# A change to a kernel

A Trainium2 kernel in raw Bass. Each change is traced through the code before it is run; then its result is given, and at the end why.

## The inputs

From the reference program:

~~~python
kernel_name = 'mk_adj_ffn_d1_adj_r2_4bbfc5'
~~~

The reference program's inputs, by name, type and shape:

~~~text
x: float32 [10000, 128]
adj: float32 [10000, 10000]
L0_gnn_item_feat: float32 [10000, 128]
L0_gnn_W_item: float32 [128, 128]
L0_gnn_b_item: float32 [128]
L0_gnn_W_user: float32 [128, 128]
L0_gnn_b_user: float32 [128]
L0_ffn_gate_w: float32 [128, 8]
L0_ffn_gate_b: float32 [8]
L0_ffn_w1: float32 [8, 128, 512]
L0_ffn_b1: float32 [8, 512]
L0_ffn_w2: float32 [8, 512, 128]
L0_ffn_b2: float32 [8, 128]
~~~

## The kernel

This version passes the check below. Parts that the changes do not touch are left out, as marked.

~~~python
from contextlib import ExitStack
import concourse.bass as bass
from concourse import mybir
ALU = mybir.AluOpType
ACT = mybir.ActivationFunctionType
AX = mybir.AxisListType
F32 = mybir.dt.float32
F32R = mybir.dt.float32r
U32 = mybir.dt.uint32
HID = 128
USERS = 10000
ITEMS = 10000
TILES = 4
TP = 125
BLOCK = TILES * TP
BLOCKS = USERS // BLOCK
FULL = ITEMS // 128
REM = ITEMS - FULL * 128
CHUNKS = FULL + 1
SIZES = [4] * 19 + [3]
GROUPS = len(SIZES)
FIRST = [sum(SIZES[:g]) for g in range(GROUPS)]
GMAX = max(SIZES)
RAW = 5
HI_RING = 4
LO_RING = 4
PER_RAW = GROUPS // RAW
PEEL = 4
COUNTED = BLOCKS - 3
assert sum(SIZES) == CHUNKS and GMAX <= 4 and BLOCKS * BLOCK == USERS
EXPERTS = 8
FF = 512
FC = FF // 128
CAP = -(-5 * USERS // (4 * EXPERTS))
SLOT_P = 98
UNIT = 4 * SLOT_P
UNITS_E = -(-CAP // UNIT)
SLOTS_E = UNITS_E * UNIT
SLOTS = EXPERTS * SLOTS_E
UNITS = EXPERTS * UNITS_E
RUN = 14
RUNS = SLOTS_E // RUN
EDGE = EXPERTS * RUN
assert SLOTS_E % RUN == 0 and max(RUNS, EDGE) <= TP
BODY = 2 * UNITS_E
LAG_IN, LAG_MID, LAG_Y, LAG_OUT = 1, 2, 3, 5
REC = 132
C_GATE, C_RSTD, C_NB, C_TOK = 128, 129, 130, 131
NO_TOKEN = 16384
BEYOND = 1.0e6
EPS = 1e-5
CLIP = 1.0e4
W2 = FC * HID + FC + 1
COLS = {}
_at = 0
for _name, _n in (("ident", 128), ("tri", TP), ("rev", TILES * EXPERTS), ("tok", 2 * TILES),
                  ("w_user", HID), ("gate_w", EXPERTS), ("gate_b", TILES * EXPERTS),
                  ("run_at", 1), ("run_no", EXPERTS), ("edge_of", EXPERTS),
                  ("starts", RUNS), ("edge_no", 1), ("edge_at", 1), ("b_user", 1)):
    COLS[_name] = (_at, _at + _n)
    _at += _n
NCONST = _at
def build(nc, adj_m, adj_r, items_t, x, consts, item_consts, w1, w2, rec_d, out):
    ctx = ExitStack()
    with ctx:
        def sb(name, shape, dt=F32):
            return ctx.enter_context(nc.sbuf_tensor(name, shape, dt))
        def sem(name):
            return ctx.enter_context(nc.semaphore(name))
        cst = sb("cst", [128, NCONST])
        def const(name, rows=128):
            a, b = COLS[name]
            return cst[0:rows, a:b]
        ident = const("ident")
        h_hi = sb("h_hi", [128, CHUNKS * HID], F32R)
        h_lo = sb("h_lo", [128, CHUNKS * HID], F32R)
        raw = sb("raw", [128, RAW, GMAX * BLOCK])
        a_hi = sb("a_hi", [128, HI_RING, GMAX * BLOCK], F32R)
        a_lo = sb("a_lo", [128, LO_RING, GMAX * BLOCK], F32R)
        early = sb("early", [128, max(3 * GMAX * HID, 2 * FF + 2 * W2)])
        items = early[:, 0:2 * GMAX * HID].rearrange("p (r n) -> p r n", r=2)
        zeros = early[:, 0:RUN * REC]
        h_raw = early[:, 2 * GMAX * HID:3 * GMAX * HID]
        xb = sb("xb", [TP, 2, TILES, HID])
        rows = sb("rows", [TP, TILES, HID])
        colsT = sb("colsT", [128, BLOCK])
        gnn = sb("gnn", [128, BLOCK])
        w_item, b_item = gnn[:, 0:HID], gnn[:, HID:2 * HID]
        rec = sb("rec", [TP, 2, TILES, REC])
        ones = sb("ones", [TP, TP])
        counts = sb("counts", [TP, EXPERTS])
        neghalf = sb("neghalf", [TP, TILES])
        st = sb("st", [TP, TILES, 6])
        mv = sb("mv", [TP, TILES, 2])
        ve = sb("ve", [TP, TILES])
        xst = sb("xst", [TP, TILES, 6])
        xmv = sb("xmv", [TP, TILES, 2])
        xve = sb("xve", [TP, TILES])
        xrs = sb("xrs", [TP, TILES])
        xnb = sb("xnb", [TP, TILES])
        carrier_dve = sb("carrier_dve", [1, 1])
        carrier_pool = sb("carrier_pool", [TP, 3])
        lg = sb("lg", [TP, TILES, EXPERTS])
        lgm = sb("lgm", [TP, TILES, EXPERTS])
        mx = sb("mx", [TP, TILES])
        ex = sb("ex", [TP, TILES, EXPERTS])
        exs = sb("exs", [TP, TILES])
        wmask = sb("wmask", [TP, TILES, EXPERTS])
        best = sb("best", [TP, TILES])
        oh = sb("oh", [TP, TILES, EXPERTS])
        run = sb("run", [TP, TILES, EXPERTS])
        place = sb("place", [TP, TILES, EXPERTS])
        placed = sb("placed", [TP, TILES, EXPERTS])
        pos1 = sb("pos1", [TP, TILES])
        drop = sb("drop", [TP, TILES])
        slotf = sb("slotf", [TP, TILES])
        slot = sb("slot", [TP, 2, TILES], U32)
        tok = sb("tok", [TP, 2, TILES])
        kept_out = sb("kept_out", [TP, 2, TILES], U32)
        over = sb("over", [TP, TILES])
        cut = sb("cut", [TP, EXPERTS])
        used = sb("used", [RUNS, EXPERTS])
        clear_runs = sb("clear_runs", [RUNS, EXPERTS], U32)
        cut_of = sb("cut_of", [EDGE, EXPERTS])
        begun = early[0:EDGE, RUN * REC:RUN * REC + RUNS]
        edge, runs_begun, edge_no, edge_slot, taken = (sb(name, [EDGE, 1]) for name in
                                                       ("edge", "runs_begun", "edge_no", "edge_slot", "taken"))
        clear_edge = sb("clear_edge", [EDGE, 1], U32)
        base = sb("base", [TP, TILES])
        wb1 = early[:, 0:2 * FF].rearrange("p (r n) -> p r n", r=2)
        wb2 = early[:, 2 * FF:2 * FF + 2 * W2].rearrange("p (r n) -> p r n", r=2)
        tail_at = [0]
        rawf = raw[:, :, :].rearrange("p r n -> p (r n)")
        def tail(rows, ring, *shape):
            n = 1
            for s in shape:
                n *= s
            a = tail_at[0]
            tail_at[0] += ring * n
            assert tail_at[0] <= RAW * GMAX * BLOCK
            v = rawf[0:rows, a:a + ring * n]
            if len(shape) == 1:
                return v.rearrange("p (r a) -> p r a", r=ring)
            return v.rearrange("p (r a b) -> p r a b", r=ring, a=shape[0])
        hm = tail(128, 2, FC, UNIT)
        recq = tail(SLOT_P, BODY, 4, REC)
        x2q = tail(SLOT_P, 2, 4, HID)
        x2q_hi, x2q_lo = (t[:, 0, 0:2 * UNIT].rearrange("p (r n) -> p r n", r=2) for t in (a_hi, a_lo))
        w1_hi, w1_lo = (t[:, 1, 0:2 * FF].rearrange("p (r n) -> p r n", r=2) for t in (a_hi, a_lo))
        yT = [t[:, 0:UNIT] for t in (gnn, colsT)]
        y = tail(SLOT_P, 1, 4, HID)
        ypos = xb[0:SLOT_P, 0, :, :].rearrange("p j d -> p (j d)").unsqueeze(1)
        yneg = xb[0:SLOT_P, 1, :, :].rearrange("p j d -> p (j d)").unsqueeze(1)
        ymask = rows[0:SLOT_P, :, :].rearrange("p j d -> p (j d)").unsqueeze(1)
        yout = tail(SLOT_P, 2, 4, HID)
        toki = sb("toki", [SLOT_P, BODY, 4], U32)
        bank = [ctx.enter_context(nc.psum_tensor(f"bank{i}", [128, 512], F32)) for i in range(8)]
        acc = bank[0:2]
        ps_gnn, ps_x, ps_g, ps_h0, ps_h1 = bank[2:7]
        ps_logit = ps_g[0:TP, 0:TILES * EXPERTS].rearrange("p (j e) -> p j e", j=TILES)
        ps_count = bank[7][0:TP, 0:EXPERTS]
        ps_total = bank[7][0:TP, EXPERTS:2 * EXPERTS]
        ps_h = [ps_h0, ps_h1]
        ps_mid, ps_in, ps_y, ps_out = bank[0:4], bank[4], bank[5], bank[6]
        consts_loaded = sem("consts_loaded")
        zeros_set = sem("zeros_set")
        total_done = sem("total_done")
        clear_runs_ready = sem("clear_runs_ready")
        clear_edge_ready = sem("clear_edge_ready")
        runs_cleared = sem("runs_cleared")
        edges_cleared = sem("edges_cleared")
        scattered = [sem(f"scattered{i}") for i in range(2)]
        passed_on = [sem(f"passed_on{i}") for i in range(2)]
        set_up = sem("set_up")
        items_loaded = [sem(f"items_loaded{i}") for i in range(2)]
        h_product = sem("h_product")
        h_biased = sem("h_biased")
        h_hi_ready = sem("h_hi_ready")
        h_lo_ready = sem("h_lo_ready")
        raw_loaded = [sem(f"raw_loaded{i}") for i in range(RAW)]
        hi_ready = sem("hi_ready")
        lo_ready = sem("lo_ready")
        hi_used = sem("hi_used")
        lo_used = sem("lo_used")
        x_loaded = [sem(f"x_loaded{i}") for i in range(2)]
        x_var = sem("x_var")
        x_rstd = sem("x_rstd")
        x_norm = sem("x_norm")
        xl_ready = sem("xl_ready")
        xl_turned = sem("xl_turned")
        xlT_ready = sem("xlT_ready")
        users_done = sem("users_done")
        gnn_ready = sem("gnn_ready")
        gnn_turned = sem("gnn_turned")
        x1_ready = sem("x1_ready")
        var_ready = sem("var_ready")
        rstd_ready = sem("rstd_ready")
        norm_ready = sem("norm_ready")
        x2_ready = sem("x2_ready")
        x2_turned = sem("x2_turned")
        x2T_ready = sem("x2T_ready")
        logits_done = sem("logits_done")
        shifted = sem("shifted")
        exp_done = sem("exp_done")
        run_ready = sem("run_ready")
        count_done = sem("count_done")
        slots_ready = sem("slots_ready")
        dve_chain = sem("dve_chain")
        dve_unused_chain = sem("dve_unused_chain")
        x_chain_done = sem("x_chain_done")
        x1_chain_done = sem("x1_chain_done")
        weights_loaded = [sem(f"weights_loaded{i}") for i in range(2)]
        recq_loaded = [sem(f"recq_loaded{i}") for i in range(BODY)]
        x2q_ready = sem("x2q_ready")
        x2q_turned = sem("x2q_turned")
        x2q_hi_ready = sem("x2q_hi_ready")
        x2q_lo_ready = sem("x2q_lo_ready")
        w1_hi_ready = sem("w1_hi_ready")
        w1_lo_ready = sem("w1_lo_ready")
        mid_done = sem("mid_done")
        hm_ready = sem("hm_ready")
        y_done = sem("y_done")
        yT_ready = sem("yT_ready")
        y_turned = sem("y_turned")
        yout_ready = sem("yout_ready")
        y_gated = sem("y_gated")
        y_parts = sem("y_parts")
# ... lines 228 to 230 left out
            def __init__(self, eng, s, per):
                self.eng, self.s, self.per, self.n, self.base = eng, s, per, 0, 0
            def round(self, r):
                assert self.n in (0, self.per), (self.n, self.per)
                self.n, self.base = 0, r * self.per
            def did(self, ins):
                ins.then_inc(self.s, 1)
                self.n += 1
            def link(self, ins):
                self.did(ins)
                self.eng.wait_ge(self.s, self.base + self.n)
        def blocks(eng, body):
            for i in range(PEEL // 2):
                for q in range(2):
                    body(i, q)
            with eng.Fori(PEEL // 2, BLOCKS // 2 - 1) as i:
                for q in range(2):
                    body(i, q)
            for q in range(2):
                body(BLOCKS // 2 - 1, q)
        def steps(eng, step):
            for k in range(BODY):
                step(0, k, k)
            with eng.Fori(1, UNITS // BODY) as i:
                for k in range(BODY):
                    step(i, k, None)
            for s in range(UNITS, UNITS + LAG_OUT):
                step(s // BODY, s % BODY, s)
        def has(at, lag):
            return at is None or 0 <= at - lag < UNITS
        def group_cols(g):
            return SIZES[g] * BLOCK
        def loads(b, g):
            extra = 1 if g % RAW == (GROUPS - 1) % RAW else 0
            return (b * (PER_RAW + extra) + g // RAW + 1 + (1 if g == GROUPS - 1 else 0)) * 16
        def wait_on_dve(dve, s, n):
            dve.wait_ge(s, n)
            nc.vector.memset(carrier_dve[:, :], 0.0)
        def wait_on_pool(pool, s, n, cell=0):
            pool.wait_ge(s, n)
            return nc.gpsimd.tensor_tensor(carrier_pool[:, cell:cell + 1], ones[:, 0:1], ones[:, 0:1], ALU.add)
        block = ctx.enter_context(nc.Block())
        @block.sync
        def _(sp):
            x_rows = x.rearrange("(r j) d -> r (j d)", j=TILES)
            parts = ((0, 112), (112, TP))
            def load_items(g):
                if g >= 2:
                    sp.wait_ge(h_product, g - 1)
                a = FIRST[g] * 128
                b = min(a + SIZES[g] * 128, ITEMS)
                sp.dma_start(items[:, g % 2, 0:b - a], items_t[:, a:b]).then_inc(items_loaded[g % 2], 16)
            def load_x(i, q):
                b = i * 2 + q
                for lo, hi in parts:
                    sp.dma_start(xb[lo:hi, q, :, :].rearrange("p j d -> p (j d)"),
                                 x_rows[bass.ds(b * TP + lo, hi - lo), :]).then_inc(x_loaded[q], 16)
            def body(i, q):
                b = i * 2 + q
                fixed = isinstance(b, int)
                for g in range(GROUPS):
                    if not fixed or b > 0 or g >= RAW:
                        sp.wait_ge(lo_ready, b * GROUPS + g - RAW + 1)
                    last = g == GROUPS - 1
                    n = (SIZES[g] - last) * BLOCK
                    a = FIRST[g] * BLOCK
                    adj_b = adj_m[b] if fixed else adj_m[bass.ds(b, 1), :, :].rearrange("o p n -> (o p) n")
                    sp.dma_start(raw[:, g % RAW, 0:n], adj_b[:, a:a + n],
                                 max_dma_last_dim=16384).then_inc(raw_loaded[g % RAW], 16)
                    if last:
                        rem_b = adj_r[b] if fixed else adj_r[bass.ds(b, 1), :, :].rearrange("o p n -> (o p) n")
                        sp.dma_start(raw[0:REM, g % RAW, n:n + BLOCK], rem_b).then_inc(raw_loaded[g % RAW], 16)
                    if fixed and b == 0 and g + 2 < GROUPS:
                        load_items(g + 2)
                    if fixed and b == 0 and g == 6:
                        load_x(0, 1)
                    if not fixed or 0 < b < BLOCKS - 1:
                        if g == 14:
                            sp.wait_ge(x1_ready, b)
                            load_x(i + q, 1 - q)
# ... lines 311 to 316 left out
            def load_weights(e, slot_, wait):
                if wait:
                    sp.wait_ge(yT_ready, (e - 1) * UNITS_E)
                w1_e = w1[bass.ds(e, 1), :, :].rearrange("o p n -> (o p) n")
                w2_e = w2[bass.ds(e, 1), :, :].rearrange("o p n -> (o p) n")
                sp.dma_start(wb1[:, slot_, :], w1_e).then_inc(weights_loaded[slot_], 16)
                sp.dma_start(wb2[:, slot_, :], w2_e).then_inc(weights_loaded[slot_], 16)
            rec_units = rec_d.rearrange("(r j) c -> r (j c)", j=4)
            def load_rec(q, k, wait):
                if wait:
                    sp.wait_ge(toki_ready, q - BODY + 1)
                    sp.wait_ge(yout_ready, q - BODY + 1)
                sp.dma_start(recq[:, k, :, :].rearrange("p j c -> p (j c)"),
                             rec_units[bass.ds(q * SLOT_P, SLOT_P), :]).then_inc(recq_loaded[k], 16)
# ... lines 331 to 349 left out
        def _(act):
            act.wait_ge(consts_loaded, 32)
            def h_high(g):
                act.wait_ge(h_biased, g + 1)
                a, n = FIRST[g] * HID, SIZES[g] * HID
                m = n - HID if g == GROUPS - 1 else n
                last = nc.scalar.copy(h_hi[:, a:a + m], h_raw[:, 0:m])
                if m < n:
                    last = nc.scalar.copy(h_hi[0:REM, a + m:a + n], h_raw[0:REM, m:n])
                last.then_inc(h_hi_ready, 1)
            def high(b, g):
                act.wait_ge(raw_loaded[g % RAW], loads(b, g))
                if not isinstance(b, int) or b > 0 or g >= HI_RING:
                    act.wait_ge(hi_used, b * GROUPS + g - HI_RING + 1)
                    act.wait_ge(lo_ready, b * GROUPS + g - HI_RING + 1)
                m = group_cols(g)
                nc.scalar.copy(a_hi[:, g % HI_RING, 0:m], raw[:, g % RAW, 0:m]).then_inc(hi_ready, 1)
            def take_gnn(n, q):
                act.wait_ge(lo_used, (n + 1) * GROUPS)
                if not isinstance(n, int) or n > 0:
                    act.wait_ge(gnn_turned, n)
                nc.scalar.activation(gnn[:, 0:BLOCK], acc[q][:, 0:BLOCK], ACT.Identity,
                                     bias=const("b_user")).then_inc(gnn_ready, 1)
            def normalize_x(b, q):
                act.wait_ge(x_norm, b + 1)
                if not isinstance(b, int) or b > 1:
                    act.wait_ge(x2_turned, b - 1)
                for j in range(TILES):
                    last = nc.scalar.activation(rows[:, j, :], xb[:, q, j, :], ACT.Identity,
                                                scale=xrs[:, j:j + 1], bias=xnb[:, j:j + 1])
                last.then_inc(xl_ready, 1)
            def take_xl(b):
                act.wait_ge(xl_turned, b + 1)
                if not isinstance(b, int) or b > 1:
                    act.wait_ge(logits_done, b - 1)
                nc.scalar.copy(colsT[:, :], ps_x[:, 0:BLOCK]).then_inc(xlT_ready, 1)
            def normalize_x1(n, q):
                act.wait_ge(norm_ready, n + 1)
                if not isinstance(n, int) or n < BLOCKS - 1:
                    act.wait_ge(xl_turned, n + 2)
                for j in range(TILES):
                    last = nc.scalar.activation(rows[:, j, :], rec[:, q, j, 0:HID], ACT.Identity,
                                                scale=rec[:, q, j, C_RSTD:C_RSTD + 1],
                                                bias=rec[:, q, j, C_NB:C_NB + 1])
                last.then_inc(x2_ready, 1)
            def take_x2(n):
                act.wait_ge(x2_turned, n + 1)
                if not isinstance(n, int) or n < BLOCKS - 1:
                    act.wait_ge(users_done, n + 2)
                nc.scalar.copy(colsT[:, :], ps_x[:, 0:BLOCK]).then_inc(x2T_ready, 1)
            def exps(m):
                act.wait_ge(shifted, m + 1)
                nc.scalar.activation(ex[:, :, :], lgm[:, :, :], ACT.Exp).then_inc(exp_done, 1)
            def body(i, q):
                b = i * 2 + q
                fixed = isinstance(b, int)
                for g in range(GROUPS):
                    high(b, g)
                    if fixed and b == 0 and g + 1 < GROUPS:
                        h_high(g + 1)
                    if g == 4 and (not fixed or b > 0):
                        take_gnn(b - 1, 1 - q)
                    if g == 6:
                        normalize_x(b, q)
                    if g == 7 and (not fixed or b > 1):
                        exps(b - 2)
                    if g == 12:
                        take_xl(b)
                    if g == 13 and (not fixed or b > 0):
                        normalize_x1(b - 1, 1 - q)
                    if g == 18 and (not fixed or b > 0):
                        take_x2(b - 1)
# ... lines 422 to 428 left out
            def bias_of(k, lag, col):
                return wb2[:, (k - lag) // UNITS_E % 2, FC * HID + col:FC * HID + col + 1]
# ... lines 431 to 467 left out
        def _(dve):
# ... lines 469 to 475 left out
            def each(t):
                return t[:, :].unsqueeze(2).broadcast_to([TP, TILES, EXPERTS])
            def h_bias(g):
# ... lines 479 to 481 left out
                n = SIZES[g]
                m = n - 1 if g == GROUPS - 1 else n
                last = v.tensor_tensor(h_raw[:, 0:m * HID].rearrange("p (c d) -> p c d", d=HID),
                                       ps_h[g % 2][:, 0:m * HID].rearrange("p (c d) -> p c d", d=HID),
# ... lines 486 to 490 left out
            def h_low(g):
                dve.wait_ge(h_hi_ready, g + 1)
                a, n = FIRST[g] * HID, SIZES[g] * HID
                m = n - HID if g == GROUPS - 1 else n
                last = v.tensor_tensor(h_lo[:, a:a + m], h_raw[:, 0:m], h_hi[:, a:a + m].bitcast(F32), ALU.subtract)
                if m < n:
                    last = v.tensor_tensor(h_lo[0:REM, a + m:a + n], h_raw[0:REM, m:n],
                                           h_hi[0:REM, a + m:a + n].bitcast(F32), ALU.subtract)
                last.then_inc(h_lo_ready, 1)
            def low(b, g):
                dve.wait_ge(hi_ready, b * GROUPS + g + 1)
                if not isinstance(b, int) or b > 0 or g >= LO_RING:
                    dve.wait_ge(lo_used, b * GROUPS + g - LO_RING + 1)
                m = group_cols(g)
                v.tensor_tensor(a_lo[:, g % LO_RING, 0:m], raw[:, g % RAW, 0:m],
                                a_hi[:, g % HI_RING, 0:m].bitcast(F32), ALU.subtract).then_inc(lo_ready, 1)
            def variance(rows_of, stats, means, out_var, own_chain, done):
                for j in range(TILES):
                    last = v.bn_stats(stats[:, j, :], rows_of[:, j, 0:HID])
                own_chain.did(last)
                wait_on_dve(dve, own_chain.s, own_chain.base + own_chain.n)
                for j in range(TILES):
                    last = v.bn_aggr(means[:, j, :], stats[:, j, :])
                own_chain.link(last)
                v.tensor_scalar(out_var[:, :].unsqueeze(2), means[:, :, 1:2], EPS, None,
                                ALU.add).then_inc(done, 1)
            def x_variance(i, q):
                b = i * 2 + q
                x_chain.round(b)
                dve.wait_ge(x_loaded[q], (i + 1) * 32)
                variance(xb[:, q, :, :], xst, xmv, xve, x_chain, x_var)
            def x_offset(b):
                dve.wait_ge(x_rstd, b + 1)
                if not isinstance(b, int) or b > 0:
                    dve.wait_ge(xl_ready, b)
                v.scalar_tensor_tensor(out=xnb[:, :].unsqueeze(2), in0=xmv[:, :, 0:1], scalar=-1.0,
                                       in1=xrs[:, :].unsqueeze(2), op0=ALU.mult,
                                       op1=ALU.mult).then_inc(x_norm, 1)
            def add_x(n, q, pairs):
                x1_chain.round(n)
                dve.wait_ge(gnn_turned, n + 1)
                if not isinstance(n, int) or n > 1:
                    dve.wait_ge(scattered[q], pairs * (TILES * 16))
                    dve.wait_ge(passed_on[q], pairs * (TILES * 16))
                v.scalar_tensor_tensor(out=rec[:, q, :, 0:HID],
                                       in0=ps_gnn[0:TP, :].rearrange("p (j d) -> p j d", j=TILES), scalar=0.0,
                                       in1=xb[:, q, :, :], op0=ALU.max, op1=ALU.add).then_inc(x1_ready, 1)
                dve.wait_ge(x1_ready, n + 1)
                variance(rec[:, q, :, :], st, mv, ve, x1_chain, var_ready)
            def x1_offset(n, q):
                dve.wait_ge(rstd_ready, n + 1)
                v.scalar_tensor_tensor(out=rec[:, q, :, C_NB:C_NB + 1], in0=mv[:, :, 0:1], scalar=-1.0,
                                       in1=rec[:, q, :, C_RSTD:C_RSTD + 1], op0=ALU.mult,
                                       op1=ALU.mult).then_inc(norm_ready, 1)
            def choose(n):
# ... lines 546 to 558 left out
                chain.link(v.tensor_tensor(run[:, 2, :], run[:, 1, :], oh[:, 2, :], ALU.add))
                v.tensor_tensor(run[:, 3, :], run[:, 2, :], oh[:, 3, :], ALU.add).then_inc(run_ready, 1)
            def find_unused():
                dve.wait_ge(total_done, 1)
                unused_chain.round(0)
                unused_chain.link(v.tensor_scalar(cut[:, :], ps_total, float(CAP), None, ALU.min))
                unused_chain.did(v.tensor_scalar(used[:, :], cut[0:RUNS, :], const("run_at", RUNS), BEYOND,
                                                 ALU.is_gt, ALU.mult))
                unused_chain.link(v.tensor_tensor(cut_of[:, :], cut[0:EDGE, :], const("edge_of", EDGE), ALU.mult))
                unused_chain.link(v.tensor_reduce(edge[:, :], cut_of[:, :], AX.X, ALU.add))
                v.tensor_tensor(clear_runs[:, :], used[:, :], const("run_no", RUNS),
                                ALU.add).then_inc(clear_runs_ready, 1)
            def find_edges():
                unused_chain.link(v.tensor_scalar(begun[:, :], const("starts", EDGE), edge[:, :], None, ALU.is_lt))
                unused_chain.link(v.tensor_reduce(runs_begun[:, :], begun[:, :], AX.X, ALU.add))
                unused_chain.did(v.tensor_scalar(edge_no[:, :], runs_begun[:, :], float(RUN), const("edge_no", EDGE),
                                                 ALU.mult, ALU.add))
                unused_chain.link(v.tensor_scalar(edge_slot[:, :], runs_begun[:, :], float(RUN),
                                                  const("edge_at", EDGE), ALU.mult, ALU.add))
                unused_chain.link(v.tensor_tensor(taken[:, :], edge[:, :], edge_no[:, :], ALU.is_gt))
                v.scalar_tensor_tensor(out=clear_edge[:, :], in0=taken[:, :], scalar=BEYOND,
                                       in1=edge_slot[:, :], op0=ALU.mult, op1=ALU.add).then_inc(clear_edge_ready, 1)
            def assign(n, q):
                dve.wait_ge(count_done, n + 1)
                dve.wait_ge(run_ready, n + 1)
                chain.link(v.tensor_tensor(place[:, :, :], run[:, :, :],
                                           ps_count.unsqueeze(1).broadcast_to([TP, TILES, EXPERTS]), ALU.add))
# ... lines 586 to 602 left out
            def body(i, q):
                b = i * 2 + q
                fixed = isinstance(b, int)
                for g in range(GROUPS):
                    low(b, g)
                    if fixed and b == 0 and g + 1 < GROUPS:
                        h_low(g + 1)
                    if fixed and b == 0 and g + 2 < GROUPS:
                        h_bias(g + 2)
                    if g == 1:
                        x_offset(b)
                    if g == 2 and (not fixed or b > 1):
                        choose(b - 2)
                    if g == 7 and (not fixed or b > 1):
                        assign(b - 2, q)
                    if g == 8 and (not fixed or b > 0):
                        add_x(b - 1, 1 - q, i + q - 1)
                    if g == 9 and fixed and b == BLOCKS - 1:
                        find_unused()
                    if g == 10 and (not fixed or b > 0):
                        x1_offset(b - 1, 1 - q)
                    if g == 11 and fixed and b == BLOCKS - 1:
                        find_edges()
                    if g == 19 and (not fixed or b < BLOCKS - 1):
                        x_variance(i + q, 1 - q)
# ... lines 628 to 642 left out
            x1_offset(BLOCKS - 1, 1)
            choose(BLOCKS - 1)
            assign(BLOCKS - 1, 1)
            def step(i, k, at):
                s = i * BODY + k
                if has(at, 0) and k % UNITS_E == 0:
                    e = k // UNITS_E
                    dve.wait_ge(w1_hi_ready, i * 2 + e + 1)
                    v.tensor_tensor(w1_lo[:, e, :], wb1[:, e, :], w1_hi[:, e, :].bitcast(F32),
                                    ALU.subtract).then_inc(w1_lo_ready, 1)
                if has(at, LAG_IN):
                    u = (k - LAG_IN) % 2
                    dve.wait_ge(x2q_hi_ready, s)
                    v.tensor_tensor(x2q_lo[:, u, :], ps_in[:, 0:UNIT], x2q_hi[:, u, :].bitcast(F32),
                                    ALU.subtract).then_inc(x2q_lo_ready, 1)
                if has(at, LAG_OUT):
                    u, r = (k - LAG_OUT) % 2, (k - LAG_OUT) % BODY
                    n = s - LAG_OUT
                    dve.wait_ge(y_turned, n + 1)
                    yf = y[:, 0, :, :].rearrange("p j d -> p (j d)")
                    if at is None or at > LAG_OUT:
                        dve.wait_ge(yout_ready, n)
                    v.tensor_tensor(y[:, 0, :, :], ps_out[0:SLOT_P, :].rearrange("p (j d) -> p j d", j=4),
                                    recq[:, r, :, C_GATE:C_GATE + 1].broadcast_to([SLOT_P, 4, HID]),
                                    ALU.mult).then_inc(y_gated, 1)
                    dve.wait_ge(y_gated, n + 1)
                    v.tensor_scalar(ypos[:, 0, :], yf, 0.0, CLIP, ALU.max, ALU.min)
                    v.tensor_scalar(yneg[:, 0, :], yf, 0.0, -CLIP, ALU.min, ALU.max)
                    v.tensor_scalar(ymask[:, 0, :].bitcast(U32), yf, 0.0, 0.0, ALU.mult,
                                    ALU.not_equal).then_inc(y_parts, 1)
                    dve.wait_ge(y_parts, n * 3 + 1)
                    v.tensor_tensor(ypos[:, 0, :], ypos[:, 0, :], yneg[:, 0, :], ALU.add).then_inc(y_parts, 1)
                    wait_on_dve(dve, y_parts, n * 3 + 2)
                    v.copy_predicated(yf, ymask[:, 0, :].bitcast(U32), ypos[:, 0, :]).then_inc(y_parts, 1)
                    dve.wait_ge(y_parts, n * 3 + 3)
                    if at is None or at - LAG_OUT >= 2:
                        dve.wait_ge(sent[u], (i * (BODY // 2) + (k - LAG_OUT) // 2) * 64)
                    v.tensor_tensor(yout[:, u, :, :], y[:, 0, :, :], recq[:, r, :, 0:HID],
                                    ALU.add).then_inc(yout_ready, 1)
            steps(dve, step)
        @block.gpsimd
        def _(pool):
            p = nc.gpsimd
            def x_scale(b):
                pool.wait_ge(x_var, b + 1)
                if not isinstance(b, int) or b > 0:
                    pool.wait_ge(xl_ready, b)
                p.tensor_tensor(xrs[:, :], xve[:, :], neghalf[:, :], ALU.pow).then_inc(x_rstd, 1)
            def x1_scale(n, q):
                pool.wait_ge(var_ready, n + 1)
                p.tensor_tensor(rec[:, q, :, C_RSTD:C_RSTD + 1], ve[:, :].unsqueeze(2),
                                neghalf[:, :].unsqueeze(2), ALU.pow).then_inc(rstd_ready, 1)
            def scatter(m, q):
                wait_on_pool(pool, slots_ready, m + 1, q)
                for j in range(TILES):
                    p.indirect_dma_start(rec_d, bass.IndirectOffsetOnAxis(ap=slot[:, q, j:j + 1], axis=0),
                                         rec[:, q, j, :], None, bounds_check=SLOTS - 1,
                                         oob_is_err=False).then_inc(scattered[q], 16)
                for j in range(TILES):
                    p.indirect_dma_start(out, bass.IndirectOffsetOnAxis(ap=kept_out[:, q, j:j + 1], axis=0),
                                         rec[:, q, j, 0:HID], None, bounds_check=USERS - 1,
                                         oob_is_err=False).then_inc(passed_on[q], 16)
            def set_zeros():
                pool.wait_ge(h_lo_ready, GROUPS)
                p.memset(zeros[0:TP, :], 0.0).then_inc(zeros_set, 1)
                pool.wait_ge(zeros_set, 1)
            def clear_edges():
                pool.wait_ge(clear_edge_ready, 1)
                p.indirect_dma_start(rec_d, bass.IndirectOffsetOnAxis(ap=clear_edge[:, :], axis=0),
                                     zeros[0:EDGE, 0:REC], None, bounds_check=SLOTS - 1,
                                     oob_is_err=False).then_inc(edges_cleared, 16)
            def clear_slots():
                pool.wait_ge(clear_runs_ready, 1)
                for e in range(EXPERTS):
                    p.indirect_dma_start(rec_d.rearrange("(n r) c -> n (r c)", r=RUN),
                                         bass.IndirectOffsetOnAxis(ap=clear_runs[:, e:e + 1], axis=0),
                                         zeros[0:RUNS, :], None, bounds_check=SLOTS // RUN - 1,
                                         oob_is_err=False).then_inc(runs_cleared, 16)
            def body(i, q):
                b = i * 2 + q
                fixed = isinstance(b, int)
                if not fixed or b > 1:
                    scatter(b - 2, q)
                if not fixed or b > 0:
                    x1_scale(b - 1, 1 - q)
                if fixed and b == BLOCKS - 1:
                    clear_edges()
                    clear_slots()
                if not fixed or b < BLOCKS - 1:
                    x_scale(b + 1)
            pool.wait_ge(set_up, 4)
            x_scale(0)
            body(0, 0)
            set_zeros()
            body(0, 1)
            for i in range(1, PEEL // 2):
                for q in range(2):
                    body(i, q)
            with pool.Fori(PEEL // 2, BLOCKS // 2 - 1) as i:
                for q in range(2):
                    body(i, q)
            for q in range(2):
                body(BLOCKS // 2 - 1, q)
            x1_scale(BLOCKS - 1, 1)
            pool.wait_ge(edges_cleared, 16)
            pool.wait_ge(runs_cleared, EXPERTS * 16)
            scatter(BLOCKS - 2, 0)
            scatter(BLOCKS - 1, 1)
            def step(i, k, at):
                n = i * BODY + (k - LAG_OUT)
                if has(at, LAG_OUT):
                    pool.wait_ge(toki_ready, n + 1)
                    pool.wait_ge(yout_ready, n + 1)
                if has(at, LAG_OUT - 1):
                    r = (k - LAG_OUT + 1) % BODY
                    wait_on_pool(pool, recq_loaded[r], (i + (k - LAG_OUT + 1) // BODY + 1) * 16, 2)
                    p.tensor_scalar(toki[:, r, :].unsqueeze(2), recq[:, r, :, C_TOK:C_TOK + 1],
                                    float(NO_TOKEN), None, ALU.add).then_inc(toki_ready, 1)
                if has(at, LAG_OUT):
                    for j in range(4):
                        p.indirect_dma_start(out, bass.IndirectOffsetOnAxis(
                            ap=toki[:, (k - LAG_OUT) % BODY, j:j + 1], axis=0),
                            yout[:, (k - LAG_OUT) % 2, j, :], None, bounds_check=USERS - 1,
                            oob_is_err=False).then_inc(sent[(k - LAG_OUT) % 2], 16)
            steps(pool, step)
        @block.tensor
        def _(pe):
            def h_chunks(g):
                pe.wait_ge(items_loaded[g % 2], 16 * (g // 2 + 1))
                if g >= 2:
                    pe.wait_ge(h_biased, g - 1)
                for c in range(SIZES[g]):
                    m = REM if FIRST[g] + c == FULL else 128
                    last = nc.tensor.matmul(ps_h[g % 2][0:m, c * HID:(c + 1) * HID],
                                            items[:, g % 2, c * 128:c * 128 + m], w_item,
                                            start=True, stop=True)
                last.then_inc(h_product, 1)
            def high_part(b, q, g):
                fixed = isinstance(b, int)
                if fixed and b == 0:
                    pe.wait_ge(h_hi_ready, g + 1)
                    pe.wait_ge(h_lo_ready, g + 1)
                elif g == 0 and (not fixed or b > 1):
                    pe.wait_ge(gnn_ready, b - 1)
                pe.wait_ge(hi_ready, b * GROUPS + g + 1)
                for c in range(SIZES[g]):
                    m = REM if FIRST[g] + c == FULL else 128
                    k = FIRST[g] + c
                    a = a_hi[0:m, g % HI_RING, c * BLOCK:(c + 1) * BLOCK]
                    nc.tensor.matmul(acc[q][:, 0:BLOCK], h_hi[0:m, k * HID:(k + 1) * HID], a,
                                     start=(k == 0), stop=False)
                    last = nc.tensor.matmul(acc[q][:, 0:BLOCK], h_lo[0:m, k * HID:(k + 1) * HID], a,
                                            start=False, stop=False)
                last.then_inc(hi_used, 1)
            def low_part(b, q, g):
                pe.wait_ge(lo_ready, b * GROUPS + g + 1)
                for c in range(SIZES[g]):
                    m = REM if FIRST[g] + c == FULL else 128
                    k = FIRST[g] + c
                    last = nc.tensor.matmul(acc[q][:, 0:BLOCK], h_hi[0:m, k * HID:(k + 1) * HID],
                                            a_lo[0:m, g % LO_RING, c * BLOCK:(c + 1) * BLOCK],
                                            start=False, stop=(k == CHUNKS - 1))
                last.then_inc(lo_used, 1)
            def turn_x(b):
                pe.wait_ge(xl_ready, b + 1)
                if not isinstance(b, int) or b > 1:
                    pe.wait_ge(x2T_ready, b - 1)
                for j in range(TILES):
                    last = nc.tensor.transpose(ps_x[:, j * TP:(j + 1) * TP], rows[:, j, :], ident[0:TP, 0:TP])
                last.then_inc(xl_turned, 1)
            def users(b, q):
                pe.wait_ge(xlT_ready, b + 1)
                nc.tensor.matmul(acc[q][:, 0:BLOCK], const("w_user"), colsT[:, :], start=False,
                                 stop=False).then_inc(users_done, 1)
            def turn_gnn(n):
                pe.wait_ge(gnn_ready, n + 1)
                if not isinstance(n, int) or n > 0:
                    pe.wait_ge(x1_ready, n)
                for j in range(TILES):
                    last = nc.tensor.transpose(ps_gnn[0:TP, j * HID:(j + 1) * HID], gnn[:, j * TP:(j + 1) * TP],
                                               ident)
                last.then_inc(gnn_turned, 1)
            def turn_x2(n):
                pe.wait_ge(x2_ready, n + 1)
                if not isinstance(n, int) or n < BLOCKS - 1:
                    pe.wait_ge(xlT_ready, n + 2)
                for j in range(TILES):
                    last = nc.tensor.transpose(ps_x[:, j * TP:(j + 1) * TP], rows[:, j, :], ident[0:TP, 0:TP])
                last.then_inc(x2_turned, 1)
            def logits(n):
                pe.wait_ge(x2T_ready, n + 1)
                for j in range(TILES):
                    last = nc.tensor.matmul(ps_logit[:, j, :], colsT[:, j * TP:(j + 1) * TP], const("gate_w"),
                                            start=True, stop=True)
                last.then_inc(logits_done, 1)
            def count(m):
                pe.wait_ge(run_ready, m + 1)
                nc.tensor.matmul(ps_count, const("tri", TP), run[:, 3, :], start=True, stop=False)
                nc.tensor.matmul(ps_count, ones[:, :], counts[:, :], start=False, stop=True).then_inc(count_done, 1)
            def total(m):
                nc.tensor.matmul(ps_total, ones[:, :], run[:, 3, :], start=True, stop=False)
                nc.tensor.matmul(ps_total, ones[:, :], counts[:, :], start=False, stop=True).then_inc(total_done, 1)
            def body(i, q):
                b = i * 2 + q
                fixed = isinstance(b, int)
                for g in range(GROUPS):
                    if fixed and b == 0 and g + 2 < GROUPS:
                        h_chunks(g + 2)
                    high_part(b, q, g)
                    if g > 0:
                        low_part(b, q, g - 1)
                    elif not fixed or b > 0:
                        low_part(b - 1, 1 - q, GROUPS - 1)
                    if g == 4 and (not fixed or b > 1):
                        if fixed and b == BLOCKS - 1:
                            total(b - 2)
                        count(b - 2)
                    if g == 5 and (not fixed or b > 0):
                        turn_gnn(b - 1)
                    if g == 8:
                        turn_x(b)
                    if g == 14:
                        users(b, q)
                    if g == 15 and (not fixed or b > 0):
                        turn_x2(b - 1)
                    if g == 18 and (not fixed or b > 0):
                        logits(b - 1)
            pe.wait_ge(consts_loaded, 32)
            pe.wait_ge(set_up, 4)
            h_chunks(0)
            h_chunks(1)
            blocks(pe, body)
            low_part(BLOCKS - 1, 1, GROUPS - 1)
            count(BLOCKS - 2)
            turn_gnn(BLOCKS - 1)
            turn_x2(BLOCKS - 1)
            logits(BLOCKS - 1)
            count(BLOCKS - 1)
            def step(i, k, at):
                s = i * BODY + k
                if has(at, LAG_IN):
                    pe.wait_ge(x2q_ready, s)
                    if at is None or at > LAG_IN:
                        pe.wait_ge(x2q_lo_ready, s - 1)
                    for j in range(4):
                        last = nc.tensor.transpose(ps_in[:, j * SLOT_P:(j + 1) * SLOT_P],
                                                   x2q[:, (k - LAG_IN) % 2, j, :], ident[0:SLOT_P, 0:SLOT_P])
                    last.then_inc(x2q_turned, 1)
                if has(at, LAG_OUT):
                    pe.wait_ge(yT_ready, s - LAG_OUT + 1)
                    if at is None or at > LAG_OUT:
                        pe.wait_ge(y_gated, s - LAG_OUT)
                    for j in range(4):
                        last = nc.tensor.transpose(ps_out[0:SLOT_P, j * HID:(j + 1) * HID],
                                                   yT[(k - LAG_OUT) % 2][:, j * SLOT_P:(j + 1) * SLOT_P], ident)
                    last.then_inc(y_turned, 1)
                if has(at, LAG_MID):
                    w, u = (k - LAG_MID) // UNITS_E % 2, (k - LAG_MID) % 2
                    pe.wait_ge(w1_lo_ready, i * 2 + (k - LAG_MID) // UNITS_E + 1)
                    pe.wait_ge(x2q_lo_ready, s - 1)
                    for f in range(FC):
                        if at is None or at > LAG_MID:
                            pe.wait_ge(hm_ready, (s - 3) * FC + f + 1)
                        cols = slice(f * 128, (f + 1) * 128)
                        mid = ps_mid[f][:, 0:UNIT]
                        nc.tensor.matmul(mid, w1_hi[:, w, cols], x2q_hi[:, u, :], start=True, stop=False)
                        nc.tensor.matmul(mid, w1_lo[:, w, cols], x2q_hi[:, u, :], start=False, stop=False)
                        nc.tensor.matmul(mid, w1_hi[:, w, cols], x2q_lo[:, u, :], start=False,
                                         stop=True).then_inc(mid_done, 1)
                if has(at, LAG_Y):
                    w = (k - LAG_Y) // UNITS_E % 2
                    pe.wait_ge(weights_loaded[w], (i + (k - LAG_Y) // BODY + 1) * 32)
                    pe.wait_ge(hm_ready, (s - 2) * FC)
                    if at is None or at > LAG_Y:
                        pe.wait_ge(yT_ready, s - 3)
                    for f in range(FC):
                        last = nc.tensor.matmul(ps_y[:, 0:UNIT], wb2[:, w, f * HID:(f + 1) * HID],
                                                hm[:, (k - LAG_Y) % 2, f, :], start=(f == 0), stop=(f == FC - 1))
                    last.then_inc(y_done, 1)
            steps(pe, step)
def kernel(x, adj, L0_gnn_item_feat, L0_gnn_W_item, L0_gnn_b_item, L0_gnn_W_user, L0_gnn_b_user,
           L0_ffn_gate_w, L0_ffn_gate_b, L0_ffn_w1, L0_ffn_b1, L0_ffn_w2, L0_ffn_b2):
    import numpy as np
    import concourse.bacc as bacc
    from concourse.bass_utils import run_bass_kernel_spmd
    adj_t = np.asarray(adj).reshape(BLOCKS, TP, TILES, ITEMS).transpose(0, 3, 2, 1)
    adj_m = np.ascontiguousarray(
        adj_t[:, :FULL * 128].reshape(BLOCKS, FULL, 128, TILES, TP).transpose(0, 2, 1, 3, 4)
    ).reshape(BLOCKS, 128, FULL * BLOCK)
    adj_r = np.ascontiguousarray(adj_t[:, FULL * 128:]).reshape(BLOCKS, REM, BLOCK)
    consts = np.zeros((128, NCONST), np.float32)
    def put(name, a):
        lo, hi = COLS[name]
        consts[:a.shape[0], lo:hi] = a
    q = np.arange(TP)
    put("ident", np.eye(128, dtype=np.float32))
    put("tri", (q[:, None] < q[None, :]).astype(np.float32))
    put("rev", np.tile((EXPERTS - np.arange(EXPERTS)).astype(np.float32), (TP, TILES)))
    tok = q[:, None] * TILES + np.arange(TILES)[None, :] - BLOCK
    put("tok", np.concatenate([tok - NO_TOKEN, tok + BEYOND], axis=1).astype(np.float32))
    put("w_user", np.asarray(L0_gnn_W_user).T)
    put("gate_w", np.asarray(L0_ffn_gate_w))
    put("gate_b", np.tile(np.asarray(L0_ffn_gate_b), (TP, TILES)))
    e = np.arange(EXPERTS)
    put("run_at", (np.arange(RUNS) * RUN).astype(np.float32)[:, None])
    put("run_no", (e[None, :] * (SLOTS_E // RUN) + np.arange(RUNS)[:, None]).astype(np.float32))
    r = np.arange(EDGE)
    put("edge_of", (r[:, None] // RUN == e[None, :]).astype(np.float32))
    put("starts", np.tile((np.arange(RUNS) * RUN).astype(np.float32), (EDGE, 1)))
    put("edge_no", (r % RUN - RUN).astype(np.float32)[:, None])
    put("edge_at", (r // RUN * SLOTS_E + r % RUN - RUN).astype(np.float32)[:, None])
    put("b_user", np.asarray(L0_gnn_b_user).reshape(HID, 1))
    arrays = {
        "adj_m": adj_m,
        "adj_r": adj_r,
        "items_t": np.ascontiguousarray(np.asarray(L0_gnn_item_feat).T),
        "x": np.ascontiguousarray(np.asarray(x)),
        "consts": consts,
        "item_consts": np.concatenate([np.asarray(L0_gnn_W_item).T, np.tile(np.asarray(L0_gnn_b_item), (128, 1))],
                                      axis=1),
        "w1": np.ascontiguousarray(np.asarray(L0_ffn_w1)),
        "w2": np.concatenate([
            np.asarray(L0_ffn_w2).reshape(EXPERTS, FC, 128, HID).transpose(0, 2, 1, 3).reshape(EXPERTS, 128, FC * HID),
            np.asarray(L0_ffn_b1).reshape(EXPERTS, FC, 128).transpose(0, 2, 1),
            np.asarray(L0_ffn_b2).reshape(EXPERTS, HID, 1)], axis=2),
    }
    nc = bacc.Bacc("TRN2", target_bir_lowering=False, num_devices=1)
    aps = [nc.dram_tensor(name, a.shape, mybir.dt.from_np(a.dtype), kind="ExternalInput").ap()
           for name, a in arrays.items()]
    rec_d = nc.dram_tensor("records", (SLOTS, REC), F32, kind="Internal").ap()
    out = nc.dram_tensor("out", (USERS, HID), F32, kind="ExternalOutput").ap()
    build(nc, *aps, rec_d, out)
    r = run_bass_kernel_spmd(nc, [arrays], core_ids=[0])
    return r.results[0]["out"]
~~~

## The check

Each version is built for the chip and then run in the instruction-level simulator with its race detector on. The run must end, and the outputs must be finite and agree with the reference within bounds. A version can fail by a data race, a semaphore race, a deadlock, NaN or inf, wrong values, a read of memory that it has not written, or a refusal by the build. The simulator fills memory that was never written with NaN and refuses most reads of bytes that still belong to an earlier tile.

## Change 1, to the kernel above

~~~diff
--- before.py
+++ after.py
@@ -24,6 +24,7 @@
 RAW = 5
 HI_RING = 4
 LO_RING = 4
+BEHIND = 2
 PER_RAW = GROUPS // RAW
 PEEL = 4
 COUNTED = BLOCKS - 3
@@ -849,10 +850,10 @@
                     if fixed and b == 0 and g + 2 < GROUPS:
                         h_chunks(g + 2)
                     high_part(b, q, g)
-                    if g > 0:
-                        low_part(b, q, g - 1)
+                    if g >= BEHIND:
+                        low_part(b, q, g - BEHIND)
                     elif not fixed or b > 0:
-                        low_part(b - 1, 1 - q, GROUPS - 1)
+                        low_part(b - 1, 1 - q, GROUPS + g - BEHIND)
                     if g == 4 and (not fixed or b > 1):
                         if fixed and b == BLOCKS - 1:
                             total(b - 2)
@@ -872,7 +873,8 @@
             h_chunks(0)
             h_chunks(1)
             blocks(pe, body)
-            low_part(BLOCKS - 1, 1, GROUPS - 1)
+            for g in range(GROUPS - BEHIND, GROUPS):
+                low_part(BLOCKS - 1, 1, g)
             count(BLOCKS - 2)
             turn_gnn(BLOCKS - 1)
             turn_x2(BLOCKS - 1)
~~~

### Trace

1. The diff, hunk by hunk.
 - A constant `BEHIND = 2` is added.
 - In the tensor `body`, `low_part(b, q, g - 1)` becomes `low_part(b, q, g - BEHIND)` for g >= 2. For g = 0 and 1 the previous block's groups 18 and 19 are issued. This touches the `a_lo` slots, `acc` banks 0/1, `lo_ready` and `lo_used`.
 - After `blocks`, groups 18 and 19 of the last block are issued instead of 19 alone.

2. Is every low part issued exactly once, and in order? Block 0 at g=0 and g=1 issues none, since `elif not fixed or b > 0` is false. Its g=2..19 issue groups 0..17. Block 1 at g=0 gives `GROUPS + 0 - 2` = 18 of block 0, and g=1 gives 19. A middle `Fori` block does the same with b-1 as an expression, a form already used. The tail `range(18, 20)` gives 18 and 19 of block 19. `lo_used` therefore reaches 20 per block, in group order, and each value still means the same group.

3. Does the `a_lo` ring hold? DVE `low(b, g)` writes slot g%4 after `lo_used >= b*20 + g - 3`, which means low part g-4 is finished. For b=0, g=4 it needs 1, given by `low_part(0,0,0)` at PE step 2. For b=5, g=2 it needs 99, which is group 18 of block 4, issued at PE step 0 of block 5. For g=3 it needs 100, from step 1. The read-before-overwrite order rests on that wait, whatever the lag.

4. Can the later `lo_used` close a cycle? DVE `low(g)` now needs PE through the low part of step g-2, and so every PE event at the end of step g-3. Each of those events must depend only on DVE work before `low(g)`.
 - `high_part(g-2)` needs `hi_ready` g-1. ACT `high(g-2)` needs `hi_used` and `lo_ready` for group g-6 only.
 - Step 4 `count` needs `run_ready`, from `choose` at DVE g=2, before `low(7)`.
 - Step 5 `turn_gnn` needs `gnn_ready` from ACT g=4 and `x1_ready` of the previous block, before `low(8)`.
 - Step 8 `turn_x` needs ACT g=6, which needs `x_offset` at DVE g=1.
 - Step 14 `users` needs ACT g=12 `take_xl`; ACT `high(12)` needs group 8's `lo_ready`.
 - Step 15 `turn_x2` needs `x1_offset` at DVE g=10, before `low(18)`.
 - Step 18 `logits` needs ACT g=18, whose `high` needs group 14's `lo_ready`, before the next block's `low(1)`.
 
 None depends on the DVE step it gates.

5. Does the start-up interlock differ? PE step 2 runs `h_chunks(4)`, needing `h_biased >= 3` (`h_bias(2)`, DVE g=0), then `high_part(0,0,2)`, needing `h_lo_ready >= 3` (`h_low(2)`, DVE g=1). DVE `low(0,4)` is later, so it can wait for that step. In general PE step g-2 needs `h_bias(g-2)` from DVE step g-4 and `h_low(g-2)` from step g-3. The start-up runs through.

6. `take_gnn(b-1)` waits for `lo_used >= b*20` after ACT `high(b,4)`. PE provides that at step 1, which needs `hi_ready` b*20+2, already signalled at ACT g=1. `turn_gnn` comes at step 5, so no cycle forms. In the tail, PE issues 18 and 19 before `turn_gnn(BLOCKS-1)`; the matching ACT tail lines are left out.

7. Could accumulation in `acc` break? Block b opens bank q with `start=(k == 0)`. Late low parts of b-1 write bank 1-q, so that clear does not touch their bits. Bank 1-q is reopened only in block b+1 at g=0, behind `gnn_ready >= b`, which follows `take_gnn(b-1)`. ACT reads bank 1-q only after all 20 low parts of b-1, while PE writes bank q. The Trainium skill's PSUM page makes simultaneous two-engine access to one bank the hazard; the `lo_used` wait excludes it. The final `stop` still falls on group 19, and `users` falls at step 14, before it.

8. Do the operands of the delayed matmuls survive? `h_hi` is never rewritten after block 0. Group 19's remainder chunk keeps m = REM. `a_hi` is not read by low parts, and during the blocks `raw` is read only by ACT and DVE. In the expert phase `w1_lo` and `x2q_lo` reuse slots 1 and 0, last read for groups 17 and 16. DVE reaches that phase only after the last block's count, in `assign(BLOCKS - 1, 1)`, whose `dve.wait_ge(count_done, n + 1)` follows the whole PE tail of low parts.

9. Did an earlier `lo_ready` wait on PE protect something else? `ps_count` and `counts` use `run_ready` and `count_done`, `ps_gnn` uses `x1_ready`, and `ps_h` uses `h_biased`. `logits(b-1)` overwriting `ps_logit` follows `x2T_ready`, which traces back through `norm_ready` to DVE g=10, after `choose(b-2)` at g=2. Each has its own chain.

10. The riskiest access is a `low_part` read of `a_lo`, now one step later. It is closed by `dve.wait_ge(lo_used, b * GROUPS + g - LO_RING + 1)`. Four slots cover the lag of two, no cycle was found, and sums change only in order. The forecast is a pass; the residue lies in unseen tail lines.

Verdict before the run: it passes the check (chance of passing: 94 in 100).

### Result

The version failed with a data race.

~~~text
RaceCondition: Single-core race (core 0)
READ(run) without proper synchronization with prior op WRITE(run) which is DVE instruction #1285, but this READ is only synchronized with DVE instructions through #1274.
Prior Instruction I-3569 : DVE TensorTensor wait:S[dve_chain]>=366 out=[dt.float32@run_set+24:[[32, 125], [1, 8]]] in=[dt.float32@run_set+16:[[32, 125], [1, 8]], dt.float32@oh_set+24:[[32, 125], [1, 8]]] op=AluOpType.add  update:S[run_ready]++1
Current Instruction I-7224 :  PE Matmult out=[dt.float32@bank7_set+8:[[512, 125], [1, 8]]] in=[dt.float32@run_set+24:[[32, 125], [1, 8]], dt.float32@ones_set:[[125, 125], [1, 125]]] start_tensor_calc=True stop_tensor_calc=False tile_size=(128, 128) tile_position=(0, 0) 
~~~

## Trying a fix

The message pairs the read of `run_set+24` by PE I-7224, whose other operand is `ones_set`, with the write of `run[:, 3, :]` by DVE I-3569, instruction #1285; the read is synchronized only through #1274. The PE output `bank7_set+8` is `ps_total`, so the reader is `total(b - 2)` in block 19 at g=4. It runs before `count` and has no wait. Earlier, `low_part(b, q, 3)` waited for `lo_ready` 384, after `choose(17)` at DVE g=2. The line `low_part(b, q, g - BEHIND)` now waits only for 383, signalled by `low(19, 2)` before `choose(17)`. A repair must order `total` after `run_ready` 18. Waiting inside `total` does this. The other printed PE readers of DVE results have waits of their own.

~~~diff
--- before.py
+++ after.py
@@ -842,4 +842,5 @@
                 nc.tensor.matmul(ps_count, ones[:, :], counts[:, :], start=False, stop=True).then_inc(count_done, 1)
             def total(m):
+                pe.wait_ge(run_ready, m + 1)
                 nc.tensor.matmul(ps_total, ones[:, :], run[:, 3, :], start=True, stop=False)
                 nc.tensor.matmul(ps_total, ones[:, :], counts[:, :], start=False, stop=True).then_inc(total_done, 1)
~~~

The added wait needs `run_ready` 18, which the final add of `choose(17)` signals, so both `run` and the earlier `counts` update are ordered before the read. `count(17)` already waits for that value next, so no cycle is added: `assign(17)` and `find_unused` come later on DVE. No count or space total changes. The remaining risk is a second ordering lost with the lag, most likely one involving unprinted tail lines. Chance of passing: 93 in 100.

The patched version passed the check.

The run confirms that the added wait removes the reported race and builds no deadlock; the patched version was not run on a chip. The patch cures the fault and keeps the lag of two. It gives up only a start of `total` ahead of `run_ready` 18, which `count` needs next anyway. That `assign` updates `counts` is a guess at left-out lines.

## Why change 1 failed

The deciding rule is in the Trainium skill's overview: engines are ordered only by semaphores. Before the change, a wait made for `a_lo` covered `total` by way of DVE queue order. The `hi_ready` 385 wait is no substitute, because ACT `high(19, 4)` needs only `lo_ready` 381. A chip is exposed too, since PE can read stale `run` and give `find_unused` a wrong total. The numerical effect was not run.

The trace in hindsight. Step 9 asked the right question and closed it falsely: "`ps_count` and `counts` use `run_ready` and `count_done`". It named buffers and assumed that every reader carried the wait. It never listed `run[:, 3, :]`, nor opened `total`, whose two printed matmuls had no wait before them. Step 4 named `count` alone at g = 4, though the body prints `total(b - 2)` before `count(b - 2)`; its finding of no cycle holds, since `total` had no wait.

Setting the old and the new `lo_ready` wait at that step side by side, against the order of calls in the DVE body, would have shown the fault.

Step 10 repeated the gap by calling the `a_lo` read the riskiest access and leaving the rest of the doubt to unseen tail lines, while the fault lay in printed ones. That ring does hold as step 3 counted.

To carry over. When a software pipeline's lag grows and a wait therefore asks for a smaller count, list every later instruction on that engine that reads or overwrites something that no wait of its own covers, and check whether it was relying on work of the signalling engine between the new and the old count.
